# A change to a kernel

A Trainium2 kernel in raw Bass. Each change is traced through the code before it is run; then its result is given, and at the end why.

## The inputs

The reference program's inputs, by name, type and shape:

~~~text
x: float32 [4, 512, 256]
ctx_1024: float32 [4, 1024, 256]
mask_BxSxS2_bf1: bool [4, 512, 1024]
L0_xattn_w_sim: float32 [768]
L0_xattn_b_sim: float32 [1]
L0_xattn_W_qv: float32 [1024, 256]
L0_xattn_b_qv: float32 [256]
L0_ffn_gate_w: float32 [12, 256]
L0_ffn_expert_bias: float32 [12]
L0_ffn_w1: float32 [8, 512, 256]
L0_ffn_w2: float32 [8, 256, 512]
L1_xattn_Wq: float32 [256, 256]
L1_xattn_Wkv: float32 [256, 512]
L1_xattn_Wo: float32 [256, 256]
L1_ffn_Wg: float32 [256, 8]
L1_ffn_alpha: float32 [8]
L1_ffn_ln_w: float32 [8, 256]
L1_ffn_ln_b: float32 [8, 256]
L1_ffn_fc1_w: float32 [8, 256, 1024]
L1_ffn_fc1_b: float32 [8, 1024]
L1_ffn_fc2_w: float32 [8, 1024, 256]
L1_ffn_fc2_b: float32 [8, 256]
~~~

## The kernel

This version passes the check below. Parts that the changes do not touch are left out, as marked.

~~~python
from contextlib import ExitStack
import numpy as np
import concourse.bass as bass
from concourse import mybir
F32 = mybir.dt.float32
BF16 = mybir.dt.bfloat16
F32R = mybir.dt.float32r
I32 = mybir.dt.int32
U8 = mybir.dt.uint8
ALU = mybir.AluOpType
ACT = mybir.ActivationFunctionType
AX = mybir.AxisListType
ds = bass.ds
P = 128
B, S, D = 4, 512, 256
M = 1024
T = B * S // P
TB = S // P
KD = D // P
JC = M // P
H, HD = 4, 64
SCALE = float(HD) ** -0.5
E = 8
NB = (2 * T * P - E) // P + E
NBX = NB + 1
EPS = 1e-5
BIG = 3e38
LAG = 3
PB = LAG + 1
LANES = 3
GATHERS = 6
C_IDENT = 0
C_EPS = C_IDENT + P
# ... lines 34 to 36 left out
C_PAD = C_EXP + 12 * T
C_ONES = C_PAD + 2 * NBX
C_BEFORE = C_ONES + P
C_ROW = C_BEFORE + P
C_BLK = C_ROW + P
C_TILE = C_BLK + NBX
C_END = C_TILE + 2 * T
N16 = C_END - C_ONES
# ... lines 45 to 61 left out
def apart(m, eng):
    eng.sem_inc(m.s_apart[eng is m.nc.vector], 1)
class Mem:
    pass
def load_phase(nc, m, dram):
    s_in = m.s_const
    with nc.Block() as block:
        @block.sync
        def _(sp):
# ... lines 71 to 84 stand in the diff
            nc.vector.tensor_tensor(m.m2[:], m2_e, m2_o, ALU.add).then_inc(s_v, 1)
            dve.wait_ge(s_v, 3)
            nc.vector.tensor_scalar(m.mean[:], m.mean2[:], 0.5, None, ALU.mult).then_inc(s_v, 1)
# ... lines 88 to 93 left out
        def _(act):
            act.wait_ge(s_v, 6)
            nc.scalar.activation(m.std[:], m.var[:], ACT.Sqrt, bias=m.const[:, C_EPS:C_EPS + 1]).then_inc(s_sq, 1)
# ... lines 97 to 102 stand in the diff
        sb = lambda n, s, d=F32: ctx.enter_context(nc.sbuf_tensor("a_" + n, s, d))
        ps = lambda n, s: ctx.enter_context(nc.psum_tensor("a_" + n, s, F32))
# ... lines 105 to 136 left out
        ident = m.const[:, C_IDENT:C_IDENT + P]
# ... lines 138 to 144 left out
        def run(eng, begin, step):
            begin()
            for t in range(TB):
                step(0, 0, t, False, True, True)
            with eng.Fori(0, (B - 2) // 2) as pair:
                for q in (1, 0):
                    for t in range(TB):
                        step(pair * 2 + 2 - q, q, t, True, True, True)
            for t in range(TB):
                step(B - 1, (B - 1) % 2, t, True, True, False)
            for t in range(TB):
                step(B, B % 2, t, True, False, False)
        with nc.Block() as block:
# ... lines 158 to 206 left out
                def turn(g, q):
                    pe.wait_ge(s["prob_ready"], g + 1)
                    for half, done in enumerate(("tp_lo", "tp_hi")):
                        pe.wait_ge(s["pt_lo"], g * 2 + half + 1)
                        for j in range(JC // 2):
                            at = half * 512 + j * P
                            mm = nc.tensor.transpose(tp[half][:, j * P:(j + 1) * P], prob[q][:, at:at + P], ident)
                        mm.then_inc(s[done], 1)
# ... lines 215 to 292 left out
            def _(act):
# ... lines 294 to 303 left out
                def step(b, q, t, before, now, nxt):
# ... lines 305 to 330 left out
                    if nxt and t == LAST:
# ... lines 332 to 340 stand in the diff
                dve.sem_inc(s["hq_d"], 1)
                dve.sem_inc(s["x_ready"], 2)
# ... lines 343 to 354 left out
                def step(b, q, t, before, now, nxt):
# ... lines 356 to 399 left out
                    if before and t == LAST:
                        dve.wait_ge(s["bias_added"], p + 1)
                        for half in range(2):
                            dve.wait_ge(s["proj_done"], 2 * p + half + 1)
# ... lines 404 to 409 stand in the diff
                    make_u(0)
                    u_low(0, 0)
                run(dve, begin, step)
            @block.gpsimd
            def _(pool):
# ... lines 415 to 443 left out
def attention1(nc, m, dram):
    with ExitStack() as ctx:
        sem = lambda n: nc.alloc_semaphore(name=n)
        sb = lambda n, s, d=F32: ctx.enter_context(nc.sbuf_tensor("c_" + n, s, d))
# ... lines 448 to 474 left out
        ident = m.const[:, C_IDENT:C_IDENT + P]
# ... lines 476 to 486 left out
        with nc.Block() as block:
            @block.sync
            def _(sp):
                sp.dma_start(wq[:], dram["Wq"].rearrange("(k p) d -> p k d", p=P)).then_inc(s["w_in"], 16)
                sp.dma_start(wkv[:], dram["Wkv"].rearrange("(k p) d -> p k d", p=P)).then_inc(s["w_in"], 16)
                sp.dma_start(wo[:], dram["Wo"].rearrange("(k p) d -> p k d", p=P)).then_inc(s["w_in"], 16)
                for b in range(B):
                    if b:
                        sp.wait_ge(s["ctx_lo"], KD * b)
                    sp.dma_start(ctx_t[:], dram["ctx_t"][:, b * M:(b + 1) * M]
                                 .rearrange("(k p) j -> p k j", p=P)).then_inc(s["ctx_in"], 16)
                    if b:
                        sp.wait_ge(s["mfin_ready"], TB * b)
                    sp.dma_start(mask[:], dram["mask"][b * S:(b + 1) * S, :]
                                 .rearrange("(t p) j -> p t j", p=P)).then_inc(s["mask_in"], 16)
# ... lines 502 to 585 left out
                def turn(b, u):
                    pe.wait_ge(s["prob_ready"], b * UB + u + 1)
                    if u == 0:
                        pe.wait_ge(s["v_lo"], b * 4 + 4)
                    for half, done in enumerate(("tp_lo", "tp_hi")):
                        pe.wait_ge(s["pt_lo"], b * 2 * UB + u * 2 + half + 1)
                        for j in range(JC // 2):
                            at = half * 512 + j * P
                            mm = nc.tensor.transpose(tp[half][:, j * P:(j + 1) * P], prob[u % PB][:, at:at + P], ident)
                        mm.then_inc(s[done], 1)
# ... lines 596 to 667 left out
            def _(act):
# ... lines 669 to 740 left out
                begin(0, False)
# ... lines 742 to 747 stand in the diff
                dve.sem_inc(s["x_ready"], 2)
                dve.sem_inc(s["att_ready"], 1)
# ... lines 750 to 778 left out
                def low_parts(b, u):
                    t = u % TB
                    for half in range(2):
                        js = slice(half * 4, half * 4 + 4)
                        dve.wait_ge(s["pt_hi"], b * 2 * UB + u * 2 + half + 1)
                        nc.vector.tensor_tensor(pt_lo[:, js, t * P:(t + 1) * P], tp[half][:].rearrange("p (j i) -> p j i", i=P),
                                                pt_hi[:, js, t * P:(t + 1) * P], ALU.subtract).then_inc(s["pt_lo"], 1)
# ... lines 786 to 789 left out
                def add_projection(b):
                    for half in range(2):
                        dve.wait_ge(s["proj_done"], b * 2 + half + 1)
# ... lines 793 to 798 stand in the diff
                        head_sum(b - 1, H - 1)
# ... lines 800 to 805 left out
                    if before:
# ... lines 807 to 812 stand in the diff
                            maximum(b, u)
# ... lines 814 to 828 left out
                        begin(b + 1, True)
# ... lines 830 to 835 stand in the diff
                nc.vector.tensor_tensor(wkv_lo[:], wkv[:], wkv_hi[:], ALU.subtract).then_inc(s["w_lo"], 1)
                dve.wait_ge(s["w_hi"], 2)
                nc.vector.tensor_tensor(wq_lo[:], wq[:], wq_hi[:], ALU.subtract).then_inc(s["w_lo"], 1)
# ... lines 839 to 848 left out
def experts(nc, m, dram, layer):
    first = layer == 0
    ne = 12 if first else E
    F = 512 if first else 1024
    FC = F // P
    FH = FC // 2
# ... lines 855 to 861 stand in the diff
        sem = lambda n: nc.alloc_semaphore(name=tag + n)
        sb = lambda n, s, d=F32: ctx.enter_context(nc.sbuf_tensor(tag + n, s, d))
        ident = m.const[:, C_IDENT:C_IDENT + P]
        c16 = lambda at, n: m.c16[:, at - C_ONES:at - C_ONES + n]
        w2 = sb("w2", [P, E, FC, 2, D], F32R)
        if first:
            w1 = [sb(f"w1_{q}", [P, KD, F])[:] for q in range(WL)]
            xn_all = sb("xn_all", [P, T, D])[:]
            ysum = [sb(f"ysum{k}", [P, T, D]) for k in range(2)]
        else:
            xw = sb("xw", [P, T * D])
            xn_all = xw[:].rearrange("p (t d) -> p t d", d=D)
            w1 = [xw[:, q * KD * F:(q + 1) * KD * F].rearrange("p (k f) -> p k f", f=F) for q in range(WL)]
            b1 = sb("b1", [P, E, FC])
            b2 = sb("b2", [P, E, D])
# ... lines 877 to 882 stand in the diff
# ... lines 883 to 885 left out
        sr = lambda n, s, d=F32: scratch.enter_context(nc.sbuf_tensor(tag + n, s, d))
# ... lines 887 to 889 left out
        cum = sr("cum", [P, E * T + 1])
# ... lines 891 to 894 left out
        xt = sr("xn_t", [P, TPX * 2 * KD * P])
        xn_t = [xt[:, q * 2 * KD * P:(q + 1) * 2 * KD * P].rearrange("p (a k t) -> p a k t", a=2, k=KD) for q in range(TPX)]
# ... lines 897 to 902 left out
        dlog = sr("dlog", [P, T])
        e2 = sr("e2", [P, T])
        den = sr("den", [P, T])
        galpha = sr("galpha", [P, 2, E, T])
        asum = sr("asum", [P, 2, T])
# ... lines 908 to 910 left out
        endb = sr("endb", [P, E + 1])
# ... lines 912 to 916 left out
        lane = sr("lane", [P, 2, T])
        blk = sr("blk", [P, 2, T], BF16)
# ... lines 919 to 932 stand in the diff
        yb = sb("yb", [P, D])
        xg_t = [sb(f"xg_t{q}", [P, KD, P]) for q in range(2)]
        if first:
            hid = [sb(f"hid{q}", [P, FC, P])[:] for q in range(2)]
        else:
            spare = m.x[:].rearrange("p t d -> p (t d)")
            hid = [spare[:, q * F:(q + 1) * F].rearrange("p (c t) -> p c t", t=P) for q in range(2)]
        hid_hi, hid_lo = ([sb(f"hid_{p}{q}", [P, FC, P], F32R) for q in range(2)] for p in ("hi", "lo"))
# ... lines 941 to 959 stand in the diff
        sum_in = [sem(f"sum_in{b}") for b in range(B)]
        def run(eng, step):
            def fixed(base, steps):
                for j in range(steps):
                    step(base + j, j, lambda a, lanes: base // lanes + a // lanes)
            fixed(0, STEPS)
            with eng.Fori(1, NB // STEPS) as i:
                for j in range(STEPS):
                    step(i * STEPS + j, j, lambda a, lanes, i=i: i * (STEPS // lanes) + a // lanes)
            fixed(NB - NB % STEPS, NB % STEPS)
        with nc.Block() as block:
            @block.sync
            def _(sp):
                def load_w1(n):
                    e = sp.value_load(expert_of[0:1, n:n + 1], min_val=0, max_val=E - 1)
                    sp.dma_start(w1[n % WL], dram[f"w1_{layer}"][ds(e, 1), :, :].rearrange("a p (k f) -> p (a k) f", f=F)
                                 ).then_inc(w1_in[n % WL], 16)
                sp.dma_start(gw[:], dram["gate_0" if first else "gate_1"].rearrange("(k p) e -> p k e", p=P)).then_inc(s["w_in"], 16)
                if first:
# ... lines 979 to 1006 stand in the diff
                else:
                    sp.wait_ge(s["xn_out"], 32)
                for q in range(LANES):
                    sp.wait_ge(scattered[q], 16 * (NB // LANES))
                if first:
                    for b in range(B):
                        for k in range(2):
                            sp.dma_start(ysum[k][:, b * TB:(b + 1) * TB, :],
                                         dram["ybuf"][k * ROWS + b * S:k * ROWS + (b + 1) * S, :]
# ... lines 1016 to 1021 stand in the diff
                    apart(m, pool)
                    nc.gpsimd.indirect_dma_start(out=xg[n % GATHERS][:], out_offset=None, in_=dram["rows"],
                                                 in_offset=bass.IndirectOffsetOnAxis(ap=take_slot[:, n:n + 1], axis=0)
                                                 ).then_inc(gathered[n % GATHERS], 16)
                def scatter(n):
# ... lines 1027 to 1032 left out
                    else:
# ... lines 1034 to 1038 left out
                        nc.gpsimd.indirect_dma_start(out=dram["out"], out_offset=at, in_=y[n % LANES][:], in_offset=None,
                                                     compute_op=ALU.add).then_inc(scattered[n % LANES], 16)
                pool.wait_ge(s["xn_out"], 32)
# ... lines 1042 to 1071 stand in the diff
                for i in range(PAIRS):
# ... lines 1073 to 1082 stand in the diff
                        pe.wait_ge(s["lane_ready"], n // 8 + 1)
# ... lines 1084 to 1095 stand in the diff
                    for k in range(KD):
                        mm = nc.tensor.transpose(tin[j % 2][:, k * P:(k + 1) * P], xg[j % GATHERS][:, k * P:(k + 1) * P], ident)
# ... lines 1098 to 1109 left out
                def down(n, j, e):
# ... lines 1111 to 1127 left out
                    mm.then_inc(s["down_done"], 1)
                turn0 = lambda a, lanes: a // lanes
# ... lines 1130 to 1136 stand in the diff
                    e = pe.value_load(expert_of[0:1, ds(n, 1)], min_val=0, max_val=E - 1)
                    if not last or n + 1 < NB:
                        up(n + 1, j + 1, turn)
                    if not last or n + 2 < NB:
# ... lines 1141 to 1200 stand in the diff
                V.tensor_tensor(m.m2[:], m2_e, m2_o, ALU.add).then_inc(s["stat"], 1)
                dve.wait_ge(s["stat"], 3)
                V.tensor_scalar(m.mean[:], m.mean2[:], 0.5, None, ALU.mult).then_inc(s["stat"], 1)
# ... lines 1204 to 1216 stand in the diff
                    ins.then_inc(s["step"], 1)
                    dve.wait_ge(s["step"], steps[0])
                def beside(ins):
                    steps[0] += 1
                    ins.then_inc(s["step"], 1)
# ... lines 1222 to 1244 left out
                V.tensor_tensor(dlog[:], top[:, 1, :], top[:, 0, :], ALU.subtract).then_inc(s["exp_in"], 1)
# ... lines 1246 to 1264 left out
                beside(V.tensor_scalar(blk_i[:], pos_i[:], 7, None, ALU.arith_shift_right))
# ... lines 1266 to 1271 stand in the diff
                V.tensor_scalar(val[:, :, 0, :], in_blk[:], m.const[:, C_TOKEN:C_TOKEN + 1], None, ALU.mult).then_inc(s["val_ready"], 1)
                V.tensor_tensor(val[:, :, 1, :], in_blk[:], by_b(c16(C_TILE, 2 * T)), ALU.mult).then_inc(s["val_ready"], 1)
                for n in range(2 * T):
# ... lines 1275 to 1290 stand in the diff
                after(V.tensor_scalar(den[:], e2[:], 1.0, None, ALU.add))
                after(V.reciprocal(g[:, 0, :], den[:]))
                after(V.tensor_tensor(g[:, 1, :], e2[:], g[:, 0, :], ALU.mult))
                if first:
                    after(V.tensor_tensor(zero[:], zero[:], g[:], ALU.mult))
                    after(V.tensor_tensor(wz[:], zero[:, 0, :], zero[:, 1, :], ALU.add))
# ... lines 1297 to 1314 stand in the diff
                def take_in(n, j):
                    if not first:
# ... lines 1317 to 1319 left out
                    src = tin[j % 2][:, 0:D].rearrange("p (k t) -> p k t", k=KD)
# ... lines 1321 to 1334 left out
                def result(n, j, turn):
# ... lines 1336 to 1342 left out
                        V.tensor_copy(yb[:], ya).then_inc(s["yb_ready"], 1)
# ... lines 1344 to 1346 left out
                        V.tensor_tensor(y[j % LANES][:], yl, yb[:], ALU.add).then_inc(s["y_ready"], 1)
                    else:
# ... lines 1349 to 1351 left out
                        dve.wait_ge(s["yb_ready"], n * 2 + 1)
                        V.tensor_tensor(yb[:], yl, yb[:], ALU.add).then_inc(s["yb_ready"], 1)
# ... lines 1354 to 1371 stand in the diff
                    hidden_low(n, j)
                    if not last or n + 2 < NB:
                        take_in(n + 2, j + 2)
                    result(n, j, turn)
                run(dve, step)
                if first:
# ... lines 1378 to 1380 left out
                    for b in range(B):
                        dve.wait_ge(sum_in[b], 32)
                        for k in range(2):
                            dve.wait_ge(s["x_ready"], T + TB * (2 * b + k))
# ... lines 1385 to 1390 stand in the diff
        m.sem = lambda name: top.enter_context(nc.semaphore(name))
# ... lines 1392 to 1397 stand in the diff
            sb(n, [P, T]) for n in "mean2 diff m2 mean dd var std rstd".split())
        m.nc = nc
        m.s_apart = [m.sem("apart_pool"), m.sem("apart_dve")]
        m.s_const = m.sem("const_in")
        load_phase(nc, m, dram)
# ... lines 1403 to 1409 stand in the diff
           L0_ffn_gate_w, L0_ffn_expert_bias, L0_ffn_w1, L0_ffn_w2, L1_xattn_Wq, L1_xattn_Wkv, L1_xattn_Wo,
# ... lines 1411 to 1442 left out
    dram = {n: nc.dram_tensor(f"in_{n}", a.shape, mybir.dt.from_np(a.dtype), kind="ExternalInput").ap()
# ... lines 1444 to 1449 stand in the diff
    return r.results[0]["out_x"][0:B * S].reshape(B, S, D)
~~~

## The check

Each version is built for the chip and then run in the instruction-level simulator with its race detector on. The run must end, and the outputs must be finite and agree with the reference within bounds. A version can fail by a data race, a semaphore race, a deadlock, NaN or inf, wrong values, a read of memory that it has not written, or a refusal by the build. The simulator fills memory that was never written with NaN and refuses most reads of bytes that still belong to an earlier tile. The race detector takes semaphore waits and drains, with what follows from them, as order. Queue order serves between TensorE's matmuls and transposes, except in the row-tile case below; on another engine it does not order a compute instruction's write after an earlier compute instruction's read, whatever the distance. It also counts as data races, when nothing orders them, two engines on one PSUM bank and 32-partition quadrant, reads included; two matmuls from different row tiles of one tiling mode into one bank and quadrant; and two Pool instructions in which different Q7 cores both read or both write the same 16 partitions, the cores being counted from each operand's start partition. A wait on an engine's compute instruction covers its earlier compute instructions. Most reads of SBUF or PSUM bytes last written under another tensor's name are refused, padding included.

## Change 1, to the kernel above

~~~diff
--- before.py
+++ after.py
@@ -71,14 +71,15 @@
             sp.dma_start(m.x[:], dram["x"].rearrange("(t p) d -> p t d", p=P)).then_inc(s_in, 16)
             sp.dma_start(m.const[:], dram["const"]).then_inc(s_in, 16)
             sp.wait_ge(s_in, 32)
-def layer_norm_stats(nc, m, tag):
+def layer_norm_stats(nc, m, tag, have_bn):
     with (nc.semaphore(f"{tag}_bn_done") as s_st, nc.semaphore(f"{tag}_stat_step") as s_v,
           nc.semaphore(f"{tag}_sqrt_done") as s_sq, nc.Block() as block):
         @block.vector
         def _(dve):
-            for t in range(T):
-                nc.vector.bn_stats(m.bn[:, t, :], m.x[:, t, :]).then_inc(s_st, 1)
-            dve.wait_ge(s_st, T)
+            if not have_bn:
+                for t in range(T):
+                    nc.vector.bn_stats(m.bn[:, t, :], m.x[:, t, :]).then_inc(s_st, 1)
+                dve.wait_ge(s_st, T)
             mean_e, m2_e, mean_o, m2_o = (m.bn[:, :, k] for k in (1, 2, 4, 5))
             nc.vector.tensor_tensor(m.mean2[:], mean_e, mean_o, ALU.add).then_inc(s_v, 1)
             nc.vector.tensor_tensor(m.diff[:], mean_e, mean_o, ALU.subtract).then_inc(s_v, 1)
@@ -97,6 +98,11 @@
 def normalise(nc, m, out, g):
     return nc.vector.tensor_scalar(out, m.x[:, ds(g, 1), :].rearrange("p a d -> p (a d)"),
                                    m.mean[:, ds(g, 1)], m.rstd[:, ds(g, 1)], ALU.subtract, ALU.mult)
+def batch_stats(nc, m, b):
+    for t in range(TB):
+        op = nc.vector.bn_stats(m.bn[:, ds(b * TB + t, 1), :].rearrange("p a s -> p (a s)"),
+                                m.x[:, ds(b * TB + t, 1), :].rearrange("p a d -> p (a d)"))
+    return op
 def attention0(nc, m, dram):
     with ExitStack() as ctx:
         sem = lambda n: nc.alloc_semaphore(name="a_" + n)
@@ -332,9 +338,12 @@
                         u_high(b + 1, 1 - q)
                 def begin():
                     nc.scalar.activation(m.c16[:], m.const[:, C_ONES:C_END], ACT.Copy).then_inc(s["c16_ready"], 1)
+                    nc.scalar.activation(m.ids[:], m.const[0:1, C_BLK:C_BLK + E], ACT.Copy).then_inc(s["c16_ready"], 1)
+                    nc.scalar.activation(m.nident[:], ident, ACT.Copy, scale=-1.0).then_inc(s["c16_ready"], 1)
                     split_high(0, ct_hi[0])
                     u_high(0, 0)
                 run(act, begin, step)
+                nc.scalar.activation(m.spare1[:], m.const[:, C_EPS:C_EPS + 1], ACT.Sqrt)
             @block.vector
             def _(dve):
                 dve.sem_inc(s["pt_lo"], 2)
@@ -404,6 +413,8 @@
                             xs = m.x[:, ds(p * TB + 2 * half, 2), :]
                             nc.vector.tensor_tensor(xs, xs, ex[:, half * 512:(half + 1) * 512].rearrange("p (t d) -> p t d", d=D),
                                                     ALU.add).then_inc(s["x_ready"], 1)
+                        dve.wait_ge(s["x_ready"], 2 * p + 4)
+                        batch_stats(nc, m, p)
                 def begin():
                     norm_enc(0, 0)
                     dve.wait_ge(s["w_in"], 64)
@@ -742,6 +753,7 @@
                 with act.Fori(0, B - 1) as b:
                     batch(b, True)
                 batch(B - 1, False)
+                nc.scalar.activation(m.spare1[:], m.const[:, C_EPS:C_EPS + 1], ACT.Sqrt)
             @block.vector
             def _(dve):
                 dve.sem_inc(s["pt_lo"], 2)
@@ -793,6 +805,9 @@
                         xs = m.x[:, ds(b * TB + 2 * half, 2), :]
                         nc.vector.tensor_tensor(xs, xs, av[half][:].rearrange("p (t d) -> p t d", d=D),
                                                 ALU.add).then_inc(s["x_ready"], 1)
+                def new_stats(b):
+                    dve.wait_ge(s["x_ready"], b * 2 + 4)
+                    batch_stats(nc, m, b)
                 def begin(b, before):
                     maximum(b, 0)
                     if before:
@@ -807,6 +822,8 @@
                         add_projection(b - 1)
                     v_low(b, 2)
                     v_low(b, 3)
+                    if before:
+                        new_stats(b - 1)
                 def batch(b, more):
                     for u in range(LAG, UB + LAG + 2):
                         if u < UB:
@@ -830,6 +847,7 @@
                     else:
                         head_sum(b, H - 1)
                         add_projection(b)
+                        new_stats(b)
                 for t in range(TB):
                     x_norm(0, t)
                 dve.wait_ge(s["w_hi"], 1)
@@ -855,7 +873,13 @@
     HC = FH * P
     WL = LANES if first else 2
     PAIRS = T // 2
-    TPX = 4
+    TPX = 3
+    ACT_TILES, DVE_PAIRS = 4, (5, 7)
+    POOL_LOW = () if first else (0, 1)
+    DVE_LOW = (6, 7)
+    PE_LOW = [e for e in range(E) if e not in POOL_LOW + DVE_LOW]
+    CH = FC // 2
+    PE_EARLY = 2 if first else 3
     STEPS = 6
     tag = "b_" if first else "d_"
     with ExitStack() as ctx:
@@ -877,6 +901,7 @@
             ln_w = sb("ln_w", [P, E, KD])
             ln_b = sb("ln_b", [P, E, KD])
         gate_slot = sb("gate_slot", [P, NBX])
+        gate_at = sb("gate_at", [P, NBX], I32)
         row_slot = sb("row_slot", [P, NBX], I32)
         take_slot = sb("take_slot", [P, NBX], I32)
         expert_of = sb("expert_of", [1, NBX], I32)
@@ -919,14 +944,13 @@
         in_blk = sr("in_blk", [P, 2 * T, NBX], BF16)
         in_lane = sr("in_lane", [P, 2 * T, P], BF16)
         rowf = sr("rowf", [P, NBX])
+        tile_i = sr("tile_i", [P, NBX], I32)
+        lane_at = sr("lane_at", [P, NBX], I32)
         empty = sr("empty", [P, NBX])
         bcmp = sr("bcmp", [1, NBX, E])
         bsumf = sr("bsumf", [1, NBX])
         if not first:
             alpha = sr("alpha", [P, E])
-            gpart = [sr(f"gpart{k}", [P, 2, T], BF16) for k in range(3)]
-            grest, gsum = asum, rowf
-            gval = xt[:, 0:3 * T * NBX].bitcast(BF16).rearrange("p (n a b) -> p n a b", a=3, b=NBX)
         scratch.close()
         xg = [sb(f"xg{q}", [P, D]) for q in range(GATHERS)]
         y = [sb(f"y{q}", [P, D]) for q in range(LANES)]
@@ -941,19 +965,21 @@
         turns = ExitStack()
         pr = lambda n, s: turns.enter_context(nc.psum_tensor(tag + n, s, F32))
         tpx = [pr(f"tpx{q}", [P, 512]) for q in range(TPX)]
-        lps, rank, slots, gslots = (pr(n, [P, 512]) for n in ("lps", "rank", "slots", "gslots"))
+        lps, rank, slots = (pr(n, [P, 512]) for n in ("lps", "rank", "slots"))
+        low = [pr(f"low{q}", [P, 2, D]) for q in range(2)]
         turns.close()
         ps = lambda n, s: ctx.enter_context(nc.psum_tensor(tag + n, s, F32))
         hps = [[ps(f"hps{q}{h}", [P, 512]) for h in range(2)] for q in range(2)]
         tin = [ps(f"take{q}", [P, 512]) for q in range(2)]
         yps = [ps(f"yps{q}", [P, 2, D]) for q in range(2)]
-        names = ("w_in bias_in bn_done stat sqrt_done xn_ready xn_tp xn_t_ready logit_done logit_ready "
-                 "w2_hi w2_lo step load_ready tot_ready exp_in exp_ready val_ready lane_ready slots_done "
-                 "gval_ready gslots_done expert_ready slot_ready xn_out "
+        names = ("w_in bias_in stat sqrt_done xn_act xn_dve xn_tp xn_t_act xn_t_dve logit_done logit_ready "
+                 "w2_hi w2_low_ps w2_lo_act w2_lo step load_ready tot_ready exp_in exp_ready val_ready lane_ready slots_done "
+                 "g_ready g_out expert_ready slot_ready gate_at_ready xn_out "
                  "xg_tp xg_t_ready up_done hid_ready hid_hi_ready hid_t_ready "
-                 "down_done yb_ready y_ready gate_ready out_ready x_ready").split()
+                 "down_done yb_ready y_ready out_ready x_ready").split()
         s = {n: sem(n) for n in names}
         w2_in = [sem(f"w2_in{e}") for e in range(E)]
+        gate_in = [sem(f"gate_in{q}") for q in range(LANES)]
         gathered = [sem(f"gathered{q}") for q in range(GATHERS)]
         scattered = [sem(f"scattered{q}") for q in range(LANES)]
         w1_in = [sem(f"w1_in{q}") for q in range(WL)]
@@ -979,28 +1005,36 @@
                     sp.dma_start(ebias[:], dram["ebias"].partition_broadcast(P)).then_inc(s["w_in"], 16)
                 else:
                     sp.dma_start(alpha[:], dram["alpha"].partition_broadcast(P)).then_inc(s["w_in"], 16)
-                for e in range(E):
-                    if e == E // 2:
-                        sp.wait_ge(s["xn_ready"], T)
-                        sp.dma_start(dram["rows"][0:T * P, :].rearrange("(t p) d -> p t d", p=P), xn_all).then_inc(s["xn_out"], 16)
-                        sp.dma_start(dram["rows"][T * P:(T + LANES) * P, :].rearrange("(t p) d -> p t d", p=P),
-                                     xn_all[:, 0:LANES, :]).then_inc(s["xn_out"], 16)
+                def load_w2(e):
                     sp.dma_start(w2[:, e, :, 1, :].bitcast(F32),
                                  dram[f"w2_{layer}"][e].rearrange("(c p) d -> p c d", p=P)).then_inc(w2_in[e], 16)
+                load_w2(0)
+                load_w2(1)
+                sp.wait_ge(s["xn_act"], ACT_TILES)
+                sp.wait_ge(s["xn_dve"], T - ACT_TILES)
+                sp.dma_start(dram["rows"][0:T * P, :].rearrange("(t p) d -> p t d", p=P), xn_all).then_inc(s["xn_out"], 16)
+                sp.dma_start(dram["rows"][T * P:(T + LANES) * P, :].rearrange("(t p) d -> p t d", p=P),
+                             xn_all[:, 0:LANES, :]).then_inc(s["xn_out"], 16)
+                for e in range(2, E):
+                    load_w2(e)
                 if not first:
                     sp.dma_start(b1[:], dram["b1"]).then_inc(s["bias_in"], 16)
                     sp.dma_start(b2[:], dram["b2"].partition_broadcast(P)).then_inc(s["bias_in"], 16)
                     sp.dma_start(ln_w[:], dram["ln_w"]).then_inc(s["bias_in"], 16)
                     sp.dma_start(ln_b[:], dram["ln_b"]).then_inc(s["bias_in"], 16)
-                    sp.dma_start(dram["out"][0:T * P, :].rearrange("(t p) d -> p t d", p=P), m.x[:]).then_inc(s["out_ready"], 16)
-                    sp.dma_start(dram["out"][T * P:(T + 1) * P, :], m.x[:, 0, :]).then_inc(s["out_ready"], 16)
                 sp.wait_ge(s["expert_ready"], 1)
                 if not first:
                     sp.wait_ge(s["xn_out"], 32)
                     sp.wait_ge(s["xn_tp"], PAIRS)
-                for n in range(NB):
-                    if n >= WL:
-                        sp.wait_ge(s["up_done"], 4 + 2 * (n - WL) + 2)
+                for n in range(WL):
+                    load_w1(n)
+                if not first:
+                    sp.wait_ge(s["g_ready"], 1)
+                    sp.dma_start(dram["gates"].rearrange("(p k t) a -> p k (t a)", p=P, k=2), g[:]).then_inc(s["g_out"], 16)
+                    sp.dma_start(dram["out"][0:T * P, :].rearrange("(t p) d -> p t d", p=P), m.x[:]).then_inc(s["out_ready"], 16)
+                    sp.dma_start(dram["out"][T * P:(T + 1) * P, :], m.x[:, 0, :]).then_inc(s["out_ready"], 16)
+                for n in range(WL, NB):
+                    sp.wait_ge(s["up_done"], 4 + 2 * (n - WL) + 2)
                     load_w1(n)
                 if not first:
                     sp.wait_ge(s["out_ready"], 32)
@@ -1016,6 +1050,19 @@
                                          .rearrange("(t p) d -> p t d", p=P)).then_inc(sum_in[b], 16)
             @block.gpsimd
             def _(pool):
+                for i, e in enumerate(POOL_LOW):
+                    pool.wait_ge(s["w2_hi"], i + 1)
+                    for c in range(CH):
+                        cs = slice(2 * c, 2 * c + 2)
+                        nc.gpsimd.tensor_tensor(w2[:, e, cs, 1, :], w2[:, e, cs, 1, :].bitcast(F32), w2[:, e, cs, 0, :],
+                                                ALU.subtract).then_inc(s["w2_lo"], 1)
+                def take_gate(n):
+                    if n >= LANES:
+                        pool.wait_ge(s["y_ready"], 2 + n - LANES + 1)
+                    apart(m, pool)
+                    nc.gpsimd.indirect_dma_start(out=gate_slot[:, n:n + 1], out_offset=None, in_=dram["gates"],
+                                                 in_offset=bass.IndirectOffsetOnAxis(ap=gate_at[:, n:n + 1], axis=0)
+                                                 ).then_inc(gate_in[n % LANES], 16)
                 def gather(n):
                     if n >= GATHERS:
                         pool.wait_ge(s["xg_tp"], n - GATHERS + 1)
@@ -1042,30 +1089,129 @@
                 pool.wait_ge(s["slot_ready"], 1)
                 for n in range(GATHERS):
                     gather(n)
+                if not first:
+                    pool.wait_ge(s["gate_at_ready"], 1)
+                    pool.wait_ge(s["g_out"], 16)
+                    for n in range(LANES):
+                        take_gate(n)
                 for n in range(NB):
                     if n + GATHERS < NB:
                         gather(n + GATHERS)
                     scatter(n)
+                    if not first and n + LANES < NB:
+                        take_gate(n + LANES)
+            @block.scalar
+            def _(act):
+                act.sem_inc(s["hid_ready"], 4)
+                act.sem_inc(s["w2_lo_act"], 2)
+                def high(e):
+                    act.wait_ge(w2_in[e], 16)
+                    nc.scalar.activation(w2[:, e, :, 0, :], w2[:, e, :, 1, :].bitcast(F32), ACT.Copy).then_inc(s["w2_hi"], 1)
+                chunks = [(e, c) for e in PE_LOW for c in range(CH)]
+                def low_out(first_chunk, last_chunk):
+                    for i in range(first_chunk, last_chunk):
+                        e, c = chunks[i]
+                        act.wait_ge(s["w2_low_ps"], i + 1)
+                        nc.scalar.activation(w2[:, e, 2 * c:2 * c + 2, 1, :], low[i % 2][:], ACT.Copy).then_inc(s["w2_lo_act"], 1)
+                act.wait_ge(s["stat"], 6)
+                nc.scalar.activation(m.std[:], m.var[:], ACT.Sqrt, bias=m.const[:, C_EPS:C_EPS + 1]).then_inc(s["sqrt_done"], 1)
+                act.wait_ge(s["stat"], 8)
+                for t in range(ACT_TILES):
+                    nc.scalar.activation(xn_all[:, t, :], m.x[:, t, :], ACT.Identity, scale=m.rstd[:, t:t + 1],
+                                         bias=m.nmr[:, t:t + 1]).then_inc(s["xn_act"], 1)
+                done = 0
+                for i in range(PAIRS):
+                    if i not in DVE_PAIRS:
+                        act.wait_ge(s["xn_tp"], i + 1)
+                        if i >= TPX:
+                            act.wait_ge(s["logit_done"], i - TPX + 1)
+                        nc.scalar.activation(xn_t[i % TPX].rearrange("p a k t -> p (a k t)"), tpx[i % TPX][:],
+                                             ACT.Copy).then_inc(s["xn_t_act"], 1)
+                    if i >= 2 and (first or i % 2):
+                        high(done)
+                        done += 1
+                if first:
+                    for e in range(done, E):
+                        high(e)
+                    low_out(0, 4)
+                else:
+                    for e in range(done, E - 2):
+                        high(e)
+                        low_out(4 * (e - done), 4 * (e - done) + 4)
+                act.wait_ge(s["exp_in"], 1)
+                nc.scalar.activation(e2[:], dlog[:], ACT.Exp).then_inc(s["exp_ready"], 1)
+                if not first:
+                    for e in range(E - 2, E):
+                        high(e)
+                low_out(4 if first else 4 * (E - 2 - done), len(chunks))
+                if not first:
+                    act.wait_ge(s["bias_in"], 64)
+                    act.wait_ge(s["out_ready"], 32)
+                    act.wait_ge(s["expert_ready"], 1)
+                def step(n, j, turn):
+                    q = j % 2
+                    if not first:
+                        e = act.value_load(expert_of[0:1, ds(n, 1)], min_val=0, max_val=E - 1)
+                    for h in range(2):
+                        cs = slice(h * FH, (h + 1) * FH)
+                        act.wait_ge(s["up_done"], n * 2 + h + 5)
+                        act.wait_ge(s["hid_t_ready"], n * 2 + h + 1)
+                        src = hps[q][h][:, 0:HC].rearrange("p (c t) -> p c t", t=P)
+                        if first:
+                            op = nc.scalar.activation(hid[q][:, cs, :], src, ACT.Silu)
+                        else:
+                            for c in range(FH):
+                                op = nc.scalar.activation(hid[q][:, h * FH + c, :], src[:, c, :], ACT.Gelu_apprx_tanh,
+                                                          bias=b1[:, ds(e, 1), h * FH + c])
+                        op.then_inc(s["hid_ready"], 1)
+                        if h == 0:
+                            act.wait_ge(s["down_done"], n + 1)
+                        act.wait_ge(s["hid_ready"], n * 2 + h + 5)
+                        nc.scalar.activation(hid_hi[q][:, cs, :], hid[q][:, cs, :], ACT.Copy).then_inc(s["hid_hi_ready"], 1)
+                run(act, step)
             @block.tensor
             def _(pe):
+                def warm(n, bank):
+                    for _ in range(n):
+                        nc.tensor.matmul(bank[:, 0:N16], c16(C_ONES, P), m.c16[:], start=True, stop=True)
                 def turn_pair(i):
-                    pe.wait_ge(s["xn_ready"], 2 * i + 2)
+                    if 2 * i < ACT_TILES:
+                        pe.wait_ge(s["xn_act"], 2 * i + 2)
+                    else:
+                        pe.wait_ge(s["xn_dve"], 2 * i + 2 - ACT_TILES)
                     if i >= TPX:
-                        pe.wait_ge(s["xn_t_ready"], i - TPX + 1)
+                        taken(i - TPX)
                     for a in range(2):
                         for k in range(KD):
                             at = (a * KD + k) * P
                             mm = nc.tensor.transpose(tpx[i % TPX][:, at:at + P], xn_all[:, 2 * i + a, k * P:(k + 1) * P], ident)
                     mm.then_inc(s["xn_tp"], 1)
+                def taken(i):
+                    of_dve = [j for j in DVE_PAIRS if j <= i]
+                    if i in DVE_PAIRS:
+                        pe.wait_ge(s["xn_t_dve"], len(of_dve))
+                    else:
+                        pe.wait_ge(s["xn_t_act"], i + 1 - len(of_dve))
                 def logits(i):
-                    pe.wait_ge(s["xn_t_ready"], i + 1)
+                    taken(i)
                     for a in range(2):
                         t = 2 * i + a
                         for k in range(KD):
                             mm = nc.tensor.matmul(lps[:, t * ne:(t + 1) * ne], xn_t[i % TPX][:, a, k, :], gw[:, k, :],
                                                   start=(k == 0), stop=(k == KD - 1))
                     mm.then_inc(s["logit_done"], 1)
+                def low_parts(first_expert, last_expert):
+                    for n in range(first_expert, last_expert):
+                        e = pe.value_load(m.ids[0:1, n:n + 1], min_val=0, max_val=E - 1)
+                        pe.wait_ge(s["w2_hi"], n + 1)
+                        for c in range(CH):
+                            pe.wait_ge(s["w2_lo_act"], (n - PE_LOW[0]) * CH + c + 1)
+                            nc.tensor.matmul(low[c % 2][:].rearrange("p a d -> p (a d)"), ident,
+                                             w2[:, ds(e, 1), 2 * c:2 * c + 2, 1, :].bitcast(F32), start=True, stop=False)
+                            nc.tensor.matmul(low[c % 2][:].rearrange("p a d -> p (a d)"), m.nident[:],
+                                             w2[:, ds(e, 1), 2 * c:2 * c + 2, 0, :], start=False, stop=True).then_inc(s["w2_low_ps"], 1)
                 AHEAD = 2
+                warm(12, rank)
                 for i in range(AHEAD):
                     turn_pair(i)
                 pe.wait_ge(s["w_in"], 32)
@@ -1073,10 +1219,12 @@
                     if i + AHEAD < PAIRS:
                         turn_pair(i + AHEAD)
                     logits(i)
+                low_parts(PE_LOW[0], PE_EARLY)
                 pe.wait_ge(s["load_ready"], 1)
                 nc.tensor.matmul(rank[:, 0:E * T], c16(C_ONES, P), load[:], start=True, stop=True)
                 nc.tensor.matmul(rank[:, E * T:2 * E * T], c16(C_BEFORE, P), load[:],
                                  start=True, stop=True).then_inc(s["tot_ready"], 1)
+                low_parts(PE_EARLY, PE_LOW[-1])
                 pe.wait_ge(s["val_ready"], 2)
                 for n in range(2 * T):
                     if n % 8 == 0:
@@ -1084,12 +1232,8 @@
                     mm = nc.tensor.matmul(slots[:, 0:2 * NBX], in_lane[:, n, :], val[:, n, :, :].rearrange("p a b -> p (a b)"),
                                           start=(n == 0), stop=(n == 2 * T - 1))
                 mm.then_inc(s["slots_done"], 1)
-                if not first:
-                    pe.wait_ge(s["gval_ready"], 3)
-                    for n in range(2 * T):
-                        mm = nc.tensor.matmul(gslots[:, 0:3 * NBX], in_lane[:, n, :], gval[:, n, :, :].rearrange("p a b -> p (a b)"),
-                                              start=(n == 0), stop=(n == 2 * T - 1))
-                    mm.then_inc(s["gslots_done"], 1)
+                low_parts(PE_LOW[-1], PE_LOW[-1] + 1)
+                warm(8, rank)
                 def turn_in(n, j, turn):
                     pe.wait_ge(gathered[j % GATHERS], turn(j, GATHERS) * 16 + 16)
                     pe.wait_ge(s["xg_t_ready"], n + 1)
@@ -1130,7 +1274,8 @@
                 turn_in(0, 0, turn0)
                 up(0, 0, turn0)
                 turn_in(1, 1, turn0)
-                pe.wait_ge(s["w2_lo"], E)
+                pe.wait_ge(s["w2_lo"], CH * len(POOL_LOW) + len(DVE_LOW))
+                pe.wait_ge(s["w2_lo_act"], len(PE_LOW) * CH + 2)
                 pe.wait_ge(s["expert_ready"], 1)
                 def step(n, j, turn):
                     last = isinstance(n, int)
@@ -1141,60 +1286,11 @@
                         turn_in(n + 2, j + 2, turn)
                     down(n, j, e)
                 run(pe, step)
-            @block.scalar
-            def _(act):
-                act.sem_inc(s["hid_ready"], 4)
-                def high(e):
-                    act.wait_ge(w2_in[e], 16)
-                    nc.scalar.activation(w2[:, e, :, 0, :], w2[:, e, :, 1, :].bitcast(F32), ACT.Copy).then_inc(s["w2_hi"], 1)
-                high(0)
-                act.wait_ge(s["stat"], 6)
-                nc.scalar.activation(m.std[:], m.var[:], ACT.Sqrt, bias=m.const[:, C_EPS:C_EPS + 1]).then_inc(s["sqrt_done"], 1)
-                for i in range(PAIRS):
-                    act.wait_ge(s["xn_tp"], i + 1)
-                    if i >= TPX:
-                        act.wait_ge(s["logit_done"], i - TPX + 1)
-                    nc.scalar.activation(xn_t[i % TPX].rearrange("p a k t -> p (a k t)"), tpx[i % TPX][:],
-                                         ACT.Copy).then_inc(s["xn_t_ready"], 1)
-                for e in range(1, E // 2):
-                    high(e)
-                act.wait_ge(s["exp_in"], 1)
-                nc.scalar.activation(e2[:], dlog[:], ACT.Exp).then_inc(s["exp_ready"], 1)
-                for e in range(E // 2, E):
-                    high(e)
-                if not first:
-                    act.wait_ge(s["bias_in"], 64)
-                    act.wait_ge(s["out_ready"], 32)
-                    act.wait_ge(s["expert_ready"], 1)
-                def step(n, j, turn):
-                    q = j % 2
-                    if not first:
-                        e = act.value_load(expert_of[0:1, ds(n, 1)], min_val=0, max_val=E - 1)
-                    for h in range(2):
-                        cs = slice(h * FH, (h + 1) * FH)
-                        act.wait_ge(s["up_done"], n * 2 + h + 5)
-                        act.wait_ge(s["hid_t_ready"], n * 2 + h + 1)
-                        src = hps[q][h][:, 0:HC].rearrange("p (c t) -> p c t", t=P)
-                        if first:
-                            op = nc.scalar.activation(hid[q][:, cs, :], src, ACT.Silu)
-                        else:
-                            for c in range(FH):
-                                op = nc.scalar.activation(hid[q][:, h * FH + c, :], src[:, c, :], ACT.Gelu_apprx_tanh,
-                                                          bias=b1[:, ds(e, 1), h * FH + c])
-                        op.then_inc(s["hid_ready"], 1)
-                        if h == 0:
-                            act.wait_ge(s["down_done"], n + 1)
-                        act.wait_ge(s["hid_ready"], n * 2 + h + 5)
-                        nc.scalar.activation(hid_hi[q][:, cs, :], hid[q][:, cs, :], ACT.Copy).then_inc(s["hid_hi_ready"], 1)
-                run(act, step)
             @block.vector
             def _(dve):
                 V = nc.vector
                 for credit, n in (("xg_t_ready", 2), ("up_done", 4), ("hid_t_ready", 4), ("down_done", 2), ("y_ready", 2)):
                     dve.sem_inc(s[credit], n)
-                for t in range(T):
-                    V.bn_stats(m.bn[:, t, :], m.x[:, t, :]).then_inc(s["bn_done"], 1)
-                dve.wait_ge(s["bn_done"], T)
                 mean_e, m2_e, mean_o, m2_o = (m.bn[:, :, k] for k in (1, 2, 4, 5))
                 V.tensor_tensor(m.mean2[:], mean_e, mean_o, ALU.add).then_inc(s["stat"], 1)
                 V.tensor_tensor(m.diff[:], mean_e, mean_o, ALU.subtract).then_inc(s["stat"], 1)
@@ -1204,13 +1300,18 @@
                 V.scalar_tensor_tensor(m.dd[:], m.diff[:], 0.25, m.diff[:], ALU.mult, ALU.mult).then_inc(s["stat"], 1)
                 dve.wait_ge(s["stat"], 5)
                 V.scalar_tensor_tensor(m.var[:], m.m2[:], 1.0 / D, m.dd[:], ALU.mult, ALU.add).then_inc(s["stat"], 1)
-                V.memset(cum[:, 0:1], 0.0).then_inc(s["stat"], 1)
-                V.memset(endb[:, 0:1], 0.0).then_inc(s["stat"], 1)
+                V.memset(cum[:, 0:1], 0.0)
+                V.memset(endb[:, 0:1], 0.0)
                 dve.wait_ge(s["sqrt_done"], 1)
                 V.reciprocal(m.rstd[:], m.std[:]).then_inc(s["stat"], 1)
-                dve.wait_ge(s["stat"], 9)
-                for t in range(T):
-                    normalise(nc, m, xn_all[:, t, :], t).then_inc(s["xn_ready"], 1)
+                dve.wait_ge(s["stat"], 7)
+                V.scalar_tensor_tensor(m.nmr[:], m.mean[:], -1.0, m.rstd[:], ALU.mult, ALU.mult).then_inc(s["stat"], 1)
+                for t in range(ACT_TILES, T):
+                    normalise(nc, m, xn_all[:, t, :], t).then_inc(s["xn_dve"], 1)
+                for i in DVE_PAIRS:
+                    dve.wait_ge(s["xn_tp"], i + 1)
+                    dve.wait_ge(s["logit_done"], i - TPX + 1)
+                    V.tensor_copy(xn_t[i % TPX].rearrange("p a k t -> p (a k t)"), tpx[i % TPX][:]).then_inc(s["xn_t_dve"], 1)
                 steps = [0]
                 def after(ins):
                     steps[0] += 1
@@ -1266,6 +1367,10 @@
                 after(V.tensor_scalar(lane_i[:], pos_i[:], P - 1, None, ALU.bitwise_and))
                 beside(V.tensor_copy(blk[:], blk_i[:]))
                 after(V.tensor_copy(lane[:], lane_i[:]))
+                after(V.tensor_tensor(bcmp[:], m.const[0:1, C_BLK:C_BLK + NBX].unsqueeze(2).broadcast_to([1, NBX, E]),
+                                      endb[0:1, 1:1 + E].unsqueeze(1).broadcast_to([1, NBX, E]), ALU.is_ge))
+                after(V.tensor_reduce(bsumf[:], bcmp[:], AX.X, ALU.add))
+                V.tensor_scalar(expert_of[:], bsumf[:], E - 1.0, None, ALU.min).then_inc(s["expert_ready"], 1)
                 by_b = lambda a: a.unsqueeze(2).broadcast_to([P, 2 * T, NBX])
                 after(V.tensor_tensor(in_blk[:], c16(C_BLK, NBX).unsqueeze(1).broadcast_to([P, 2 * T, NBX]),
                                       by_b(blk[:].rearrange("p k t -> p (k t)")), ALU.is_equal))
@@ -1275,16 +1380,12 @@
                     op = V.tensor_scalar(in_lane[:, n, :], c16(C_ROW, P), lane[:].rearrange("p k t -> p (k t)")[:, n:n + 1], None, ALU.is_equal)
                     if n % 8 == 7:
                         op.then_inc(s["lane_ready"], 1)
-                after(V.tensor_tensor(bcmp[:], m.const[0:1, C_BLK:C_BLK + NBX].unsqueeze(2).broadcast_to([1, NBX, E]),
-                                      endb[0:1, 1:1 + E].unsqueeze(1).broadcast_to([1, NBX, E]), ALU.is_ge))
-                after(V.tensor_reduce(bsumf[:], bcmp[:], AX.X, ALU.add))
-                V.tensor_scalar(expert_of[:], bsumf[:], E - 1.0, None, ALU.min).then_inc(s["expert_ready"], 1)
                 dve.wait_ge(s["slots_done"], 1)
-                hi_row, tile_row = slots[:, 0:NBX], slots[:, NBX:2 * NBX]
+                in_tile, tile_row = slots[:, 0:NBX], slots[:, NBX:2 * NBX]
                 pad = m.const[:, C_PAD:C_PAD + NBX] if first else m.const[:, C_PAD + NBX:C_PAD + 2 * NBX]
                 beside(V.scalar_tensor_tensor(empty[:], tile_row, 0.0, pad, ALU.is_equal, ALU.mult))
                 after(V.tensor_scalar(rowf[:], tile_row, float(P), -float(P), ALU.mult, ALU.add))
-                after(V.tensor_tensor(rowf[:], rowf[:], hi_row, ALU.add))
+                after(V.tensor_tensor(rowf[:], rowf[:], in_tile, ALU.add))
                 after(V.tensor_tensor(row_slot[:], rowf[:], empty[:], ALU.add))
                 V.tensor_scalar(take_slot[:], row_slot[:], ROWS - 1, None, ALU.bitwise_and).then_inc(s["slot_ready"], 1)
                 dve.wait_ge(s["exp_ready"], 1)
@@ -1297,18 +1398,12 @@
                 else:
                     after(V.tensor_tensor(galpha[:], pick[:], alpha[:].unsqueeze(1).unsqueeze(3).broadcast_to([P, 2, E, T]), ALU.mult))
                     after(V.tensor_reduce(asum[:], galpha[:].rearrange("p k e t -> p k t e"), AX.X, ALU.add))
-                    after(V.tensor_tensor(g[:], g[:], asum[:], ALU.mult))
-                    after(V.tensor_copy(gpart[0][:], g[:]))
-                    after(V.tensor_tensor(grest[:], g[:], gpart[0][:], ALU.subtract))
-                    after(V.tensor_copy(gpart[1][:], grest[:]))
-                    after(V.tensor_tensor(gpart[2][:], grest[:], gpart[1][:], ALU.subtract))
-                    for k in range(3):
-                        V.tensor_tensor(gval[:, :, k, :], in_blk[:], by_b(gpart[k][:].rearrange("p k t -> p (k t)")),
-                                        ALU.mult).then_inc(s["gval_ready"], 1)
-                    dve.wait_ge(s["gslots_done"], 1)
-                    after(V.tensor_copy(gsum[:], gslots[:, 0:NBX]))
-                    after(V.tensor_tensor(gsum[:], gsum[:], gslots[:, NBX:2 * NBX], ALU.add))
-                    after(V.tensor_tensor(gate_slot[:], gsum[:], gslots[:, 2 * NBX:3 * NBX], ALU.add))
+                    V.tensor_tensor(g[:], g[:], asum[:], ALU.mult).then_inc(s["g_ready"], 1)
+                    beside(V.tensor_scalar(lane_at[:], row_slot[:], P - 1, 5, ALU.bitwise_and, ALU.logical_shift_left))
+                    beside(V.tensor_scalar(tile_i[:], row_slot[:], 7, T - 1, ALU.arith_shift_right, ALU.bitwise_and))
+                    after(V.tensor_scalar(gate_at[:], row_slot[:], 8, T, ALU.arith_shift_right, ALU.bitwise_and))
+                    after(V.tensor_tensor(lane_at[:], lane_at[:], tile_i[:], ALU.add))
+                    V.tensor_tensor(gate_at[:], gate_at[:], lane_at[:], ALU.add).then_inc(s["gate_at_ready"], 1)
                     dve.wait_ge(s["bias_in"], 64)
                 dve.wait_ge(s["expert_ready"], 1)
                 dve.wait_ge(s["slot_ready"], 1)
@@ -1354,18 +1449,15 @@
                         if not fresh:
                             dve.wait_ge(scattered[j % LANES], turn(j, LANES) * 16)
                         dve.wait_ge(s["yb_ready"], n * 2 + 2)
+                        dve.wait_ge(gate_in[j % LANES], turn(j, LANES) * 16 + 16)
                         V.tensor_scalar(y[j % LANES][:], yb[:], gate_slot[:, ds(n, 1)], None, ALU.mult).then_inc(s["y_ready"], 1)
                 def weights_low(e):
                     dve.wait_ge(s["w2_hi"], e + 1)
                     V.tensor_tensor(w2[:, e, :, 1, :], w2[:, e, :, 1, :].bitcast(F32), w2[:, e, :, 0, :],
                                     ALU.subtract).then_inc(s["w2_lo"], 1)
-                ahead = 3 if first else 0
-                for e in range(ahead):
-                    weights_low(e)
                 take_in(0, 0)
-                weights_low(ahead)
                 take_in(1, 1)
-                for e in range(ahead + 1, E):
+                for e in DVE_LOW:
                     weights_low(e)
                 def step(n, j, turn):
                     last = isinstance(n, int)
@@ -1385,6 +1477,8 @@
                             for t in range(b * TB, (b + 1) * TB):
                                 V.scalar_tensor_tensor(m.x[:, t, :], ysum[k][:, t, :], g[:, k, t:t + 1], m.x[:, t, :],
                                                        ALU.mult, ALU.add).then_inc(s["x_ready"], 1)
+                        dve.wait_ge(s["x_ready"], T + TB * 2 * (b + 1))
+                        batch_stats(nc, m, b)
 def build(nc, dram):
     m = Mem()
     with ExitStack() as top:
@@ -1392,6 +1486,10 @@
         sb = lambda n, s, d=F32: top.enter_context(nc.sbuf_tensor(n, s, d))
         m.x = sb("x", [P, T, D])
         m.const = sb("const", [P, C_END])
+        m.spare1 = sb("spare1", [P, 1])
+        m.ids = sb("ids", [1, E], I32)
+        m.nident = sb("nident", [P, P], F32R)
+        m.nmr = sb("nmr", [P, T])
         m.c16 = sb("c16", [P, N16], BF16)
         m.bn = sb("bn", [P, T, 6])
         m.mean2, m.diff, m.m2, m.mean, m.dd, m.var, m.std, m.rstd = (
@@ -1403,7 +1501,7 @@
         for tag, phase in (("n0", lambda: attention0(nc, m, dram)), ("n1", lambda: experts(nc, m, dram, 0)),
                            ("n2", lambda: attention1(nc, m, dram)), ("n3", lambda: experts(nc, m, dram, 1))):
             if tag in ("n0", "n2"):
-                layer_norm_stats(nc, m, tag)
+                layer_norm_stats(nc, m, tag, tag == "n2")
             with nc.cleanup_on_exit():
                 phase()
 def kernel(x, ctx_1024, mask_BxSxS2_bf1, L0_xattn_w_sim, L0_xattn_b_sim, L0_xattn_W_qv, L0_xattn_b_qv,
@@ -1444,6 +1542,7 @@
             for n, a in host.items()}
     dram["rows"] = nc.dram_tensor("rows", [(T + LANES) * P, D], F32, kind="Internal").ap()
     dram["ybuf"] = nc.dram_tensor("ybuf", [2 * ROWS, D], F32, kind="Internal").ap()
+    dram["gates"] = nc.dram_tensor("gates", [P * 2 * T, 1], F32, kind="Internal").ap()
     dram["out"] = nc.dram_tensor("out_x", [(T + 1) * P, D], F32, kind="ExternalOutput").ap()
     build(nc, dram)
     r = run_bass_kernel_spmd(nc, [{f"in_{n}": a for n, a in host.items()}], core_ids=[0])
~~~

### Trace

1. Diff, in order.
- `layer_norm_stats` skips bn when told to. `batch_stats` is new.
- attention0: ACT also writes `m.ids`, `m.nident` and `m.spare1`. DVE adds `batch_stats`.
- attention1: `new_stats` and a spare Sqrt.
- experts: TPX goes from 4 to 3. The low halves of w2 are split over Pool, PE+ACT and DVE, with PSUM `low[2]` in place of `gslots` and one tpx.
- Gates now go through DRAM `gates`, with `gate_at`, `take_gate` and `gate_in`.
- SP loads are reordered, normalisation is split over ACT and DVE, and `expert_of` is computed earlier.

2. bn. Does each batch_stats see the finished x?
- attention0: `x_ready` has credit 2 and gains 2 per batch, so after batch p it is 2p+4, the value waited for.
- attention1: `b * 2 + 4` has the same form. `begin(b, True)` calls `new_stats(b - 1)` after `add_projection(b - 1)`, and the last batch calls it in the else arm, so all four are covered.
- First experts: the loop's first wait is T + TB*(2b+k) = 16 at b=0, so the count before the loop is T. After batch 0 the count is 16+8 = 24 = `T + TB * 2 * (b + 1)`.
- The readers of m.bn are in later blocks, after the phase ends.

3. `stat` counts: mean2 1, diff 2, m2 3, mean 4, dd 5, var 6, rstd 7, nmr 8. ACT waits for 6 before Sqrt and 8 before Identity. DVE waits for 7 before nmr and the normalise. The memsets of cum and endb lost their increments, but they precede the reciprocal on DVE and `wait_ge(s["stat"], 7)` covers earlier instructions. x*rstd + (-mean*rstd) is the same normalisation.

4. Turn pairs with TPX=3. Tiles 0..3 come from ACT (`xn_act` 2, 4 for i=0,1). Pair 2 waits `xn_dve` 2 and pair 7 waits 12.
- `taken(4)` is xn_t_act 5, `taken(5)` is xn_t_dve 1, `taken(6)` is 7-1 = 6 (ACT did 0..4 and 6), and `taken(7)` is xn_t_dve 2.
- xn_t slot reuse: DVE pair 5 writes slot 2 after `logit_done` 3 (pair 2 consumed). Pair 7 writes slot 1 after 5 (pair 4). ACT pair 6 writes slot 0 after 4.
- tpx: turn_pair(7) waits taken(4). No cycle appears, since turn_pair(3) comes after logits(0).

5. PSUM: 3 tpx + lps + rank + slots + 2 low = 8 banks. `warm` writes 456 columns (384+40+32), within a bank. If banks are reused in order, tin0 is rank, tin1 is slots and yps are the low banks.
- Does `warm(8, rank)` meet a DVE read of rank? PE has passed `val_ready` 2, which is later on DVE than the position arithmetic.
- tin follows `gathered`, hence `slot_ready`, hence the DVE reads of slots. yps writes follow `w2_lo_act` full: 6*2+2 = 14 for the first, 4*4+2 = 18 for the second. Those totals are reached only when every copy is done.

6. low_parts. Global chunk i is (n-PE_LOW[0])*CH+c. CH is 2 or 4, so c%2 equals i%2 in `low_out`. PE waits `w2_lo_act` ≥ i+1 with credit 2, meaning chunk i-2 is copied out. The group is `start=True, stop=False` then accumulate, with w from fp32 ident and -hi from `nident`. Both go to one bank, with no other group between them. The Trainium skill's page on PSUM says first_mm clears the bits and the next matmul adds, so the result is w-hi. ACT overwrites the low half only after `w2_low_ps`.

7. Deadlock among ACT, PE and DVE.
- First layer: ACT does highs 0..7, then low_out(0,4). PE supplies those four chunks from low_parts(0,2) before `load_ready`. Exp follows, then chunks 4..11 from low_parts(2,5) and (5,6).
- Second layer: highs 0,1,2 come in the pair loop at i=3,5,7. High 3 is followed by chunks 0..3 (expert 2, needing w2_hi 3). High 4 is followed by 4..7, produced after `load_ready`, which DVE gives before it waits for Exp. High 5 is followed by 8..11, then Exp, highs 6 and 7, and chunks 12..15 from expert 5 after the slots.
- SP's wait before load_w2(2) needs only the normalised tiles, which precede ACT's high(2). No cycle.

8. `w2_lo`: Pool makes 2*4 and DVE 2. PE waits for 10 (first layer 2). Only the complete sum meets it. Pool's operands all start at partition 0 and none is in PSUM.

9. Does early `expert_ready` let w1 overwrite xn in the second layer, where w1 is xw? SP still waits `xn_out` 32 and `xn_tp` 8. endb has been filled before positions are formed, as far as printed lines show; its fill is left out.

10. Gate indices. `gates` is (p k t): p*32 + k*16 + t. Lane gives (row & 127)<<5. Tile gives (row>>7)&15. Bit for k: (row>>8)&16 is row bit 12. With ROWS = 2048 that would be wrong, since k would be bit 11. But take_slot is `row_slot & (ROWS-1)` and rows has pad tiles from 2048 up, added for pad slots, which fits ROWS 4096; then bit 12 is k. ROWS itself is left out. Pad slots now take some finite gate instead of 0; `out` has a spare tile T that the return cuts off. Indices stay within 4095.

11. Orders for the gates. g → `g_ready` → SP DMA → `g_out` 16 → Pool, with `gate_at_ready`. DVE: lane_at and tile_i are `beside`, and the following `after` waits for all three. In the loop take_gate(n+3) waits y_ready n+3, given after y(n) whose own wait consumed gate_in, so each lane semaphore has one DMA in flight. DVE waits turn*16+16; STEPS 6 and base 36 keep j%3 = n%3.

12. Scratch aliasing. Gathers into xg start at `slot_ready`, while asum, galpha, e2, lane_at and tile_i are still used. xg takes the first 6*1024 = 6144 bytes of the freed area. xt alone is now 3*2048 = 6144 and stands before dlog, so all those lie beyond xg. The last read of lane_at has no DVE wait after it. Later hid_hi and hid_lo writes follow up_done, which follows take_in on DVE, whose increment covers that read. pick's place is left out; the part before xt did not move.

13. Space: new persistent bytes are about 800 (nident 512, gate_at 160, nmr 64, ids, spare1). Scratch loses about 2 KiB. Second layer's steady state is about 179196 + 28672 = 207868 against about 212,800, with hidden columns of const uncertain. That fits, near the limit.

14. New operands: the tensor_scalar pairs are shift/and on int32, and the gate add is below 2^24. `m.ids` and `nident` are written in attention0, before their readers' phases. The moving operand `w2[:, ds(e,1), 2c:2c+2, 1, :]` has 512 elements against 512 outputs.

15. No fault followed. Riskiest is the reuse of freed scratch by xg beside late gate arithmetic, closed by the 6144-byte xt in front; the ROWS value stays unseen. Forecast: it should pass.

Verdict before the run: it passes the check (chance of passing: 77 in 100).

### Result

The version passed the check. It also gave the right result on a Trainium2 chip.

## Why change 1 passed

A near version read memory that it had not written, or went out of bounds:

~~~text
RuntimeError: Attempt to read data for sbuf tensor b_w2 (id: 62) accessed memory that's potentially conflicting with
  - b_w2_raw (line 889, 
~~~

From that version to this one (the hunks that bear on the fault; 9 others are left out):

~~~diff
--- before.py
+++ after.py
@@ -886,7 +888,4 @@
         ident = m.const[:, C_IDENT:C_IDENT + P]
         c16 = lambda at, n: m.c16[:, at - C_ONES:at - C_ONES + n]
-        raw_view = ExitStack()
-        w2_raw = raw_view.enter_context(nc.sbuf_tensor(tag + "w2_raw", [P, E, FC, 2, D], F32))
-        raw_view.close()
         w2 = sb("w2", [P, E, FC, 2, D], F32R)
         if first:
@@ -1008,5 +1007,5 @@
                     sp.dma_start(alpha[:], dram["alpha"].partition_broadcast(P)).then_inc(s["w_in"], 16)
                 def load_w2(e):
-                    sp.dma_start(w2_raw[:, e, :, 1, :],
+                    sp.dma_start(w2[:, e, :, 1, :].bitcast(F32),
                                  dram[f"w2_{layer}"][e].rearrange("(c p) d -> p c d", p=P)).then_inc(w2_in[e], 16)
                 load_w2(0)
@@ -1105,7 +1104,8 @@
             def _(act):
                 act.sem_inc(s["hid_ready"], 4)
+                act.sem_inc(s["w2_lo_act"], 2)
                 def high(e):
                     act.wait_ge(w2_in[e], 16)
-                    nc.scalar.activation(w2[:, e, :, 0, :], w2_raw[:, e, :, 1, :], ACT.Copy).then_inc(s["w2_hi"], 1)
+                    nc.scalar.activation(w2[:, e, :, 0, :], w2[:, e, :, 1, :].bitcast(F32), ACT.Copy).then_inc(s["w2_hi"], 1)
                 chunks = [(e, c) for e in PE_LOW for c in range(CH)]
                 def low_out(first_chunk, last_chunk):
@@ -1201,16 +1201,14 @@
                                                   start=(k == 0), stop=(k == KD - 1))
                     mm.then_inc(s["logit_done"], 1)
-                chunks = [(e, c) for e in PE_LOW for c in range(CH)]
-                def low_parts(first_chunk, last_chunk):
-                    for i in range(first_chunk, last_chunk):
-                        e, c = chunks[i]
-                        pe.wait_ge(s["w2_hi"], e + 1)
-                        if i >= 2:
-                            pe.wait_ge(s["w2_lo_act"], i - 1)
-                        cs = slice(2 * c, 2 * c + 2)
-                        nc.tensor.matmul(low[i % 2][:], ident, w2_raw[:, e, cs, 1, :], start=True, stop=False)
-                        for a in range(2):
-                            mm = nc.tensor.matmul(low[i % 2][:, a, :], m.nident[:], w2[:, e, 2 * c + a, 0, :], start=False, stop=(a == 1))
-                        mm.then_inc(s["w2_low_ps"], 1)
+                def low_parts(first_expert, last_expert):
+                    for n in range(first_expert, last_expert):
+                        e = pe.value_load(m.ids[0:1, n:n + 1], min_val=0, max_val=E - 1)
+                        pe.wait_ge(s["w2_hi"], n + 1)
+                        for c in range(CH):
+                            pe.wait_ge(s["w2_lo_act"], (n - PE_LOW[0]) * CH + c + 1)
+                            nc.tensor.matmul(low[c % 2][:].rearrange("p a d -> p (a d)"), ident,
+                                             w2[:, ds(e, 1), 2 * c:2 * c + 2, 1, :].bitcast(F32), start=True, stop=False)
+                            nc.tensor.matmul(low[c % 2][:].rearrange("p a d -> p (a d)"), m.nident[:],
+                                             w2[:, ds(e, 1), 2 * c:2 * c + 2, 0, :], start=False, stop=True).then_inc(s["w2_low_ps"], 1)
                 AHEAD = 2
                 warm(12, rank)
~~~

The place most easily broken is the storage of `w2`. Its `1` half takes raw fp32 weights from a DMA, is read by ACT, PE, Pool and DVE, and is then overwritten with the low part in F32R. All of this now happens under one name: `load_w2` writes `w2[:, e, :, 1, :].bitcast(F32)`, `high` and the first matmul of `low_parts` read a bitcast of the same tensor, and `low_out` writes `w2`.

The near version opened `w2_raw`, closed it, and gave `w2` the same bytes. Its DMA wrote `w2_raw`, while `weights_low`, which no hunk shown changes, read `w2[:, e, :, 1, :].bitcast(F32)`. The message names exactly that conflict, a read of `b_w2` against `b_w2_raw`. The reading instruction is not shown. `weights_low` for experts 6 and 7 is a likely one, because no write under `w2` reaches that half before it reads. The deciding rule is the check's: most reads of bytes last written under another tensor's name are refused.

With one name, order still rests on semaphores. `w2_in[e]` precedes `high`, `w2_hi` precedes every low part, and `w2_low_ps` precedes the ACT overwrite. The first layer ends at `w2_lo_act` 12+2 = 14 and the second at 16+2 = 18, and PE waits for the full `w2_lo` as well, so `down` meets finished halves. What the near version would do on a chip was not run.

The trace in hindsight. The forecast was right. Steps 5 to 8 carried the w2 split: chunk i waits for `w2_lo_act` of i+1 with credit 2, and the final waits are 14, 18 and `w2_lo` 10 or 2. The trace never asked under which name the raw half of `w2` is written and read, the place where the near version fell, and called scratch reuse the riskiest access instead. Step 10 inferred ROWS 4096 from left-out lines. Step 13's 179196 includes unprinted columns of `const`. Step 9 on `endb`, step 5 on the position arithmetic and step 12 on `pick` also leaned on left-out lines. The result settles that the build found space and that the gate values were right within bounds.

To carry over. When a change reads one buffer both as raw fp32 and as F32R, check that each read goes through the tensor that last wrote those bytes, or a bitcast of it, since with a second tensor over the same bytes most reads across names are refused.
